# A change to a kernel

A Trainium2 kernel in raw Bass. Each change is traced through the code before it is run; then its result is given, and at the end why.

## The inputs

From the reference program:

~~~python
kernel_name = 'mk_seq_postln_d2_jaxref_r8_7fea7b'
~~~

The reference program's inputs, by name, type and shape:

~~~text
L0_attn_x: float32 [8, 256, 256]
L0_attn_in_proj_w: float32 [768, 256]
L0_attn_in_proj_b: float32 [768]
L0_attn_short_w: float32 [768, 1, 3]
L0_attn_short_b: float32 [768]
L0_attn_mlp_w0: float32 [64, 3]
L0_attn_mlp_b0: float32 [64]
L0_attn_sin_freq: float32 [1, 64]
L0_attn_mlp_w1: float32 [64, 64]
L0_attn_mlp_b1: float32 [64]
L0_attn_mlp_w2: float32 [64, 64]
L0_attn_mlp_b2: float32 [64]
L0_attn_mlp_w3: float32 [256, 64]
L0_attn_filter_bias: float32 [256]
L0_attn_out_proj_w: float32 [256, 256]
L0_attn_out_proj_b: float32 [256]
L0_ffn_W1: float32 [1024, 256]
L0_ffn_W2: float32 [256, 1024]
L0_ffn_W3: float32 [1024, 256]
L1_attn_Wq: float32 [256, 256]
L1_attn_Wk: float32 [256, 64]
L1_attn_Wv: float32 [256, 64]
L1_attn_Wo: float32 [256, 256]
L1_ffn_w_gate: float32 [256, 64]
L1_ffn_w_shared_up: float32 [256, 128]
L1_ffn_w_shared_down: float32 [64, 256]
L1_ffn_w_up: float32 [64, 256, 64]
L1_ffn_w_down: float32 [64, 32, 256]
~~~

## The kernel

This version passes the check below. Parts that the changes do not touch are left out, as marked.

~~~python
from contextlib import ExitStack
import concourse.bass as bass
from concourse import mybir
F32 = mybir.dt.float32
F32R = mybir.dt.float32r
BF16 = mybir.dt.bfloat16
ALU = mybir.AluOpType
ACT = mybir.ActivationFunctionType
AX_X = mybir.AxisListType.X
P = 128
NB, L, D = 8, 256, 256
TOK = NB * L
LT = L // P
DT = D // P
CH = 3 * D // P
FO = 64
HID = 1024
HT = HID // P
HQ, HKV, DH = 16, 4, 16
G = HQ // HKV
QV = HQ * DH + HKV * DH
E, EH, HS = 64, 32, 64
TOPK, CAP = 6, 128
EPT = P // EH
ET = E // EPT
LN_EPS = 1e-5
RMS_EPS = 1.1920929e-07
TWO_PI = 6.283185307179586
TWO_PI_HI = 6.28125
TWO_PI_LO = TWO_PI - TWO_PI_HI
PI_SAFE = 3.1415925
ROUND = 12582912.0
MATS = ["ident", "cos_t", "msin_t", "cos_w", "msin_w", "icos", "imsin", "sumsel", "tri", "ones", "had"]
def mixed_kernel(nc, x, xT, w_in, b_in, short_w, short_b, mlp_w0, mlp_b0, freq, mlp_w1, mlp_b1, mlp_w2, mlp_b2,
                 mlp_w3, filter_bias, w_out, b_out, w1, w3, w2, wqv, wo, wgate, ws_up, ws_down,
                 we_gate, we_val, we_down, mats, decay, pos_emb, expert_sel, out):
    with ExitStack() as ctx:
        def sb(name, shape, dt=F32):
            return ctx.enter_context(nc.sbuf_tensor(name, shape, dt))
        def sem(name):
            return ctx.enter_context(nc.semaphore(name))
        mat = {n: sb("m_" + n, [P, P]) for n in MATS}
        pos_sb = sb("pos_sb", [3, L])
        bin_sb = sb("bin_sb", [P, CH])
        sw = sb("sw", [P, 3, CH])
# ... lines 46 to 50 left out
        m3 = sb("m3", [FO, D])
        mb = sb("mb", [FO, 4])
        fb = sb("fb", [1, D])
        wout = sb("wout", [P, DT, D])
        bout = sb("bout", [P, D])
        wqv_sb = sb("wqv_sb", [P, DT, QV])
        wo_sb = sb("wo_sb", [P, G, D])
        wg_sb = sb("wg_sb", [P, DT, E])
        wsu = sb("wsu", [P, DT, 2 * HS])
        wsd = sb("wsd", [HS, D])
        rms_eps = sb("rms_eps", [P, HQ + HKV])
        mhalf = sb("mhalf", [P, HQ + HKV])
        ln_eps = sb("ln_eps", [P, LT])
        scratch = sb("scratch", [P, 1])
        def views(store, *shapes):
            got, at_word = [], 0
            for shape in shapes:
                n = 1
                for d in shape:
                    n *= d
                piece = store[:, at_word:at_word + n]
                dims = " ".join("abc"[:len(shape)])
                if len(shape) > 1:
                    piece = piece.rearrange(f"p ({dims}) -> p {dims}", **dict(zip("abc", shape)))
                got.append(piece)
                at_word += n
            return got
        store_a = sb("store_a", [P, 2 * DT * E * EH])
        weg, wev = views(store_a, (DT, E * EH), (DT, E * EH))
        win, u, uc, vT, vtok, Vr, Vi, Yr, pr0 = views(
            store_a, (DT, 3 * D), (CH, L + 2), (CH, L), (DT, L), (LT, D), (LT, D), (LT, D), (LT, D), (LT, D))
        store_b = sb("store_b", [P, 2 * DT * HID + HT * D])
        w1_sb, w3_sb, w2_sb = views(store_b, (DT, HID), (DT, HID), (HT, D))
        wed, esel_all = views(store_b, (ET, D), (ET, P))
        esel = esel_all[0:E]
        store_c = sb("store_c", [P, ET * L])
        w2_tmp, _ = views(store_c, (HT, D), (HT, D))
        prob = views(store_c, (HKV, 2 * L), (HKV, 2 * L))
        hT2, = views(store_c, (ET, L))
        xtok = sb("xtok", [P, NB * LT, D])
        xT0 = sb("xT0", [P, DT, TOK])
        x3T = xT0
        gateT = sb("gateT", [E, TOK])
        arg = sb("arg", [FO, L])
        turns = sb("turns", [FO, L])
        hf = sb("hf", [FO, L])
        Kr = sb("Kr", [P, 2, D])
        Ki = sb("Ki", [P, 2, D])
        Yi = sb("Yi", [P, LT, D])
        pr = [pr0] + [sb(f"pr{n}", [P, LT, D]) for n in (1, 2, 3)]
        yx = sb("yx", [P, DT, L])
        lnA, lnA_in = sb("lnA", [P, LT, D]), sb("lnA_in", [P, LT, D])
        x1T = sb("x1T", [P, DT, L])
        th = sb("th", [P, 2, L])
        hT = sb("hT", [P, HT, L])
        lnB, lnB_in = sb("lnB", [P, LT, D]), sb("lnB_in", [P, LT, D])
# ... lines 107 to 113 left out
        QT = sb("QT", [P, HKV, 2, L], F32R)
        KT = sb("KT", [P, HKV, L], F32R)
# ... lines 116 to 119 left out
        lnC, lnC_in = sb("lnC", [P, LT, D]), sb("lnC_in", [P, LT, D])
# ... lines 121 to 128 left out
        before = sb("before", [P, E], BF16)
        onesb = sb("onesb", [P, P], BF16)
        trib = sb("trib", [P, P], BF16)
        wtok = sb("wtok", [P, LT, P])
        stat = {k: sb("stat" + k, [P, LT, 6]) for k in "ABRD"}
        mv = {k: sb("mv" + k, [P, LT, 2]) for k in "ABRD"}
        rstd = {k: sb("rstd" + k, [P, LT]) for k in "ABRD"}
        lnD = lnB
        hs = sb("hs", [HS, L])
        ps = ctx.enter_context(nc.psum_tensor("ps", [P, 8, 512], F32))
        bank = [ps[:, n, :] for n in range(8)]
        s_mat, s_filt, s_wa, s_x, s_xT, s_wb, s_w2l, s_wc, s_wd = (sem("s_" + n) for n in (
            "mat", "filt", "wa", "x", "xT", "wb", "w2l", "wc", "wd"))
        s_out = sem("s_out")
        i_dve, i_pool, i_pe, i_act = (sem("i_" + n) for n in ("dve", "pool", "pe", "act"))
        i_w2 = sem("i_w2")
# ... lines 145 to 150 left out
        names = """a_full a_free a_u a_conv a_vT a_vtok a_Vr a_Yr a_Yi a_yx a_ln a_x1T a_dve a_pool a_var a_rstd a_kept a_Vi a_pool2
                   b_full b_free b_th b_g b_h b_ln b_x2T b_dve b_pool b_var b_rstd b_kept
                   c_qv c_sq c_ms c_rs c_q c_v c_qt c_qtc c_s c_p c_pv c_y c_den c_ssum c_yn c_wo c_ss c_rms c_wod c_tr c_x3
                   c_dve c_pool r_pool r_var r_rstd r_kept r_ln c_lg c_sc c_pick c_pos c_posd c_w c_wtr c_gateT c_before c_cnt c_ql r_dve
                   d_full d_free d_th d_h d_hs d_acc d_accd d_dve d_pool d_var d_rstd d_ln d_act d_g""".split()
        S = {n: sem(n) for n in names}
        class Chain:
            def __init__(self, eng, s, per=None):
                self.eng, self.s, self.per, self.n = eng, s, per, 0
            def begin(self, b):
                if self.n and self.per is None:
                    self.per = self.n
                self.b, self.n = b, 0
            def link(self, ins):
                self.n += 1
                ins.then_inc(self.s, 1)
            def settle(self):
                self.eng.wait_ge(self.s, self.n if self.per is None else self.b * self.per + self.n)
        def at(eng, name, b, k, per):
            eng.wait_ge(S[name], b * per + k)
        def ago(eng, name, b, k, per):
            if not (isinstance(b, int) and b == 0):
                eng.wait_ge(S[name], (b - 1) * per + k)
        def hold():
            nc.vector.memset(scratch[:, :], 0.0)
        def tiles(b):
            return bass.ds(b * LT, LT)
        def toks(b):
            return bass.ds(b * L, L)
        def halves(t):
            return t.rearrange("p (a n) -> p a n", a=2)
        ORDER = """B.up0 R.ln1 A.u0 C.qv R.ln2 B.up1 R.tr A.u1 B.up2 R.logit B.up3 C.q A.u2 B.up4 C.qt A.vT R.route
                   B.up5 A.real B.up6 A.imag B.up7 C.s0 B.down0 C.s1 A.back C.s2 A.out A.ln1 C.s3 C.s4 A.ln2 A.tr
                   C.den B.down1 B.ln1 R.pos C.out C.square B.ln2 B.tr R.weight""".split()
        def layers(eng, steps):
            def turn(a, b, c, r):
                for step in ORDER:
                    n = {"A": a, "B": b, "C": c, "R": r}[step[0]]
                    if n is not None and step in steps:
                        steps[step](n)
            turn(0, None, None, None)
            turn(1, 0, None, None)
            turn(2, 1, 0, None)
            turn(3, 2, 1, 0)
            with eng.Fori(4, NB) as i:
                turn(i, i - 1, i - 2, i - 3)
            turn(None, NB - 1, NB - 2, NB - 3)
            turn(None, None, NB - 1, NB - 2)
            turn(None, None, None, NB - 1)
        def used(eng, name, b, j):
            if j >= 2:
                at(eng, name, b, j - 1, ET + 1)
            else:
                ago(eng, name, b, ET + j, ET + 1)
        def each_batch(eng, step):
            step(0)
            with eng.Fori(1, NB) as b:
                step(b)
        block = ctx.enter_context(nc.Block())
        @block.sync
        def _(sp):
            for n, name in enumerate(MATS):
                sp.dma_start(mat[name][:, :], mats[n]).then_inc(s_mat, 16)
            for dst, src in ((pos_sb[:, :], pos_emb), (m0[:, :], mlp_w0), (m1[:, :], mlp_w1), (m2[:, :], mlp_w2),
                             (m3[:, :], mlp_w3), (mb[:, 0:1], mlp_b0), (mb[:, 1:2], mlp_b1), (mb[:, 2:3], mlp_b2),
                             (mb[:, 3:4], freq), (fb[:, :], filter_bias), (decay_sb[:, :, :], decay)):
                sp.dma_start(dst, src).then_inc(s_filt, 16)
            sp.dma_start(w2_sb[:, :, :], w2).then_inc(s_w2l, 16)
            for dst, src in ((w1_sb, w1), (w3_sb, w3)):
                sp.dma_start(dst[:, :, :], src).then_inc(s_wb, 16)
            for dst, src in ((wqv_sb[:, :, :], wqv), (wo_sb[:, :, :], wo), (wg_sb[:, :, :], wgate)):
                sp.dma_start(dst, src).then_inc(s_wc, 16)
            for dst, src in ((wsu[:, :, :], ws_up), (wsd[:, :], ws_down)):
                sp.dma_start(dst, src).then_inc(s_wd, 16)
            at(sp, "a_full", NB - 1, 9, 9)
            for dst, src in ((weg, we_gate), (wev, we_val)):
                sp.dma_start(dst, src).then_inc(s_wd, 16)
            at(sp, "b_full", NB - 1, 9, 10)
            for dst, src in ((esel, expert_sel), (wed, we_down)):
                sp.dma_start(dst, src).then_inc(s_wd, 16)
            with sp.Fori(0, NB) as b:
                at(sp, "d_ln", b, 2, 2)
                sp.dma_start(out[:, tiles(b), :], lnD[:, :, :]).then_inc(s_out, 16)
            sp.wait_ge(s_out, 16 * NB)
        @block.scalar
        def _(act):
            act.dma_start(xT0[:, :, :], xT).then_inc(s_xT, 16)
            for dst, src in ((win[:, :, :], w_in), (bin_sb[:, :], b_in), (sw[:, :, :], short_w),
                             (sbias[:, :], short_b), (wout[:, :, :], w_out), (bout[:, :], b_out)):
                act.dma_start(dst, src).then_inc(s_wa, 16)
            act.dma_start(xtok[:, :, :], x).then_inc(s_x, 16)
            for k in range(3):
                act.wait_ge(i_dve, 6 * (k + 1))
# ... lines 244 to 255 left out
            def a_vtok(b):
                at(act, "a_full", b, 4, 9)
                nc.scalar.activation(vtok[:, :, :], halves(bank[0]), ACT.Copy).then_inc(S["a_vtok"], 1)
# ... lines 259 to 268 left out
            def b_th(b, h):
                at(act, "b_full", b, h + 1, 10)
                if h >= 2:
                    at(act, "b_g", b, h - 1, 8)
                else:
                    ago(act, "b_g", b, h + 7, 8)
                nc.scalar.activation(th[:, h % 2, :], bank[1 + h % 2][:, 0:L], ACT.Tanh, scale=0.5)\
                    .then_inc(S["b_th"], 1)
# ... lines 277 to 302 left out
            def c_exp(b, n):
                at(act, "c_s", b, n + 1, 4)
                if n >= 2:
                    at(act, "c_pv", b, n - 1, 4)
                else:
                    ago(act, "c_pv", b, n + 3, 4)
                for h in range(0, HKV, 2):
                    last = nc.scalar.activation(prob[n % 2][:, h:h + 2, :], ps[:, 3 + h:5 + h, :], ACT.Exp)
                last.then_inc(S["c_p"], 1)
# ... lines 312 to 327 left out
            def c_gateT(b):
                at(act, "c_wtr", b, 1, 1)
                nc.scalar.activation(gateT[:, toks(b)], bank[7][0:E, 0:L], ACT.Copy).then_inc(S["c_gateT"], 1)
            layers(act, {"A.u0": lambda b: a_u(b, 0), "A.u1": lambda b: a_u(b, 1), "A.u2": lambda b: a_u(b, 2),
                         "A.vT": a_vtok, "A.real": lambda b: a_spec(b, 0), "A.imag": lambda b: a_spec(b, 1),
                         "A.tr": a_x1T, "B.tr": b_x2T, "C.qv": c_sq, "C.qt": c_qtc, "C.square": c_ss,
                         "R.tr": c_x3, "R.logit": c_sc, "R.weight": c_gateT,
                         **{f"B.up{h}": lambda b, h=h: b_th(b, h) for h in range(HT)},
                         **{f"C.s{n}": lambda b, n=n: c_exp(b, n) for n in range(4)}})
            at(act, "b_g", NB - 1, 8, 8)
            def d_gates(b):
                for j in range(ET + 1):
                    at(act, "d_full", b, j + 1, ET + 1)
                    used(act, "d_g", b, j)
                    n = P if j < ET else HS
                    nc.scalar.activation(th[0:n, j % 2, :], bank[2 * (j % 2)][0:n, 0:L], ACT.Tanh, scale=0.5)\
                        .then_inc(S["d_th"], 1)
            each_batch(act, d_gates)
        @block.tensor
        def _(pe):
            mm, tr = nc.tensor.matmul, nc.tensor.transpose
            ident = mat["ident"]
            pe.wait_ge(s_mat, 16 * len(MATS))
            pe.wait_ge(s_filt, 16 * 11)
            mm(bank[0][0:FO, 0:L], m0[:, :], pos_sb[:, :], start=True, stop=True).then_inc(i_pe, 1)
            pe.wait_ge(i_act, 1)
# ... lines 354 to 426 left out
            def b_up(b, h):
                if h == 0:
                    at(pe, "a_x1T", b, 1, 1)
                if h >= 2:
                    at(pe, "b_h", b, h - 1, 8)
                elif h == 0:
                    ago(pe, "b_free", b, 1, 1)
                else:
                    ago(pe, "b_x2T", b, 1, 1)
                for q, w in enumerate((w1_sb, w3_sb)):
                    for c in range(DT):
                        last = mm(halves(bank[1 + h % 2])[:, q, :], w[:, c, h * P:(h + 1) * P], x1T[:, c, :],
                                  start=c == 0, stop=c == DT - 1)
                last.then_inc(S["b_full"], 1)
# ... lines 441 to 539 left out
            def s_then_pv(n):
                def step(b):
                    if n < 4:
                        c_s(b, n)
                    if n:
                        c_pv(b, n - 1)
                return step
# ... lines 547 to 551 left out
                        "R.tr": c_tr, "R.logit": c_lg, "R.pos": c_pos, "R.weight": c_wtr,
                        **{f"B.up{h}": lambda b, h=h: b_up(b, h) for h in range(HT)},
                        **{f"C.s{n}": s_then_pv(n) for n in range(5)}})
            pe.wait_ge(s_wd, 16 * 6)
            at(pe, "c_gateT", NB - 1, 1, 1)
            at(pe, "c_wod", NB - 1, 1, 1)
            def down(b, j):
                at(pe, "d_h", b, j + 1, ET + 1)
                if j == 0:
                    ago(pe, "d_accd", b, 1, 1)
                for t in range(LT):
                    h = hT2[:, j, t * P:(t + 1) * P] if j < ET else hs[:, t * P:(t + 1) * P]
                    w = wed[:, j, :] if j < ET else wsd[:, :]
                    last = mm(bank[4 + t][:, 0:D], h, w, start=j == 0, stop=j == ET)
                if j == ET:
                    last.then_inc(S["d_acc"], 1)
            def d_experts(b):
                for j in range(ET + 1):
                    if j >= 2:
                        down(b, j - 2)
                    else:
                        used(pe, "d_h", b, j)
                    o = halves(bank[2 * (j % 2)])
                    if j < ET:
                        for q, w in enumerate((weg, wev)):
                            for c in range(DT):
                                mm(o[:, q, :], w[:, c, j * P:(j + 1) * P], x3T[:, c, toks(b)],
                                   start=c == 0, stop=c == DT - 1)
                        last = mm(bank[1 + 2 * (j % 2)][:, 0:L], esel[:, j, :], gateT[:, toks(b)],
                                  start=True, stop=True)
                    else:
                        for q in range(2):
                            for c in range(DT):
                                last = mm(o[0:HS, q, :], wsu[:, c, (1 - q) * HS:(2 - q) * HS], x3T[:, c, toks(b)],
                                          start=c == 0, stop=c == DT - 1)
                    last.then_inc(S["d_full"], 1)
                down(b, ET - 1)
                down(b, ET)
            each_batch(pe, d_experts)
        @block.vector
        def _(dve):
            V = nc.vector
            setup = Chain(dve, i_dve)
            setup.begin(0)
            dve.wait_ge(s_filt, 16 * 11)
            for k in range(3):
                dve.wait_ge(i_pe, k + 1)
# ... lines 599 to 701 left out
            def b_h(b, h):
                ch = chains["B"]
                if h == 0:
                    ch.begin(b)
                    ago(dve, "b_full", b, 9, 10)
                at(dve, "b_th", b, h + 1, 8)
                o = halves(bank[1 + h % 2])
                V.scalar_tensor_tensor(out=hT[:, h, :], in0=th[:, h % 2, :], scalar=1.0, in1=o[:, 0, :],
                                       op0=ALU.add, op1=ALU.mult).then_inc(S["b_g"], 1)
                at(dve, "b_g", b, h + 1, 8)
                V.tensor_tensor(hT[:, h, :], hT[:, h, :], o[:, 1, :], ALU.mult).then_inc(S["b_h"], 1)
# ... lines 713 to 760 left out
            def c_y(b, p):
                at(dve, "c_pv", b, 2 * p + 2, 4)
                if p == 0:
                    ago(dve, "c_wo", b, 1, 1)
                V.tensor_copy(yT[:, 2 * p:2 * p + 2, :], halves(bank[7])).then_inc(S["c_y"], 1)
# ... lines 766 to 836 left out
                         "C.s4": lambda b: c_y(b, 1), "C.den": c_yn, "C.square": c_ln,
                         "R.ln1": r_ln, "R.ln2": r_ln2, "R.route": c_route, "R.pos": c_w,
                         **{f"B.up{h}": lambda b, h=h: b_h(b, h) for h in range(HT)}})
            at(dve, "r_kept", NB - 1, 1, 1)
            def d_hidden(b):
                for j in range(ET + 1):
                    at(dve, "d_th", b, j + 1, ET + 1)
                    n = P if j < ET else HS
                    o = halves(bank[2 * (j % 2)])
                    h = hT2[:, j, :] if j < ET else hs[:, :]
                    if j == 0:
                        ago(dve, "d_acc", b, 1, 1)
                    V.scalar_tensor_tensor(out=h, in0=th[0:n, j % 2, :], scalar=1.0, in1=o[0:n, 0, :],
                                           op0=ALU.add, op1=ALU.mult).then_inc(S["d_g"], 1)
                    at(dve, "d_g", b, j + 1, ET + 1)
                    if j < ET:
                        V.tensor_tensor(h, h, o[:, 1, :], ALU.mult).then_inc(S["d_dve"], 1)
                        at(dve, "d_dve", b, j + 1, ET + LT)
                        V.tensor_tensor(h, h, bank[1 + 2 * (j % 2)][:, 0:L], ALU.mult).then_inc(S["d_h"], 1)
                    else:
                        V.scalar_tensor_tensor(out=h, in0=h, scalar=0.5, in1=o[0:HS, 1, :],
                                               op0=ALU.mult, op1=ALU.mult).then_inc(S["d_h"], 1)
                at(dve, "d_acc", b, 1, 1)
                for t in range(LT):
                    last = V.tensor_tensor(lnC_in[:, t, :], bank[4 + t][:, 0:D],
                                           xtok[:, bass.ds(b * LT + t, 1), :].rearrange("p o d -> p (o d)"), ALU.add)
                last.then_inc(S["d_accd"], 1)
                at(dve, "d_accd", b, 1, 1)
                for t in range(LT):
                    V.bn_stats(stat["D"][:, t, :], lnC_in[:, t, :]).then_inc(S["d_dve"], 1)
                at(dve, "d_dve", b, ET + LT, ET + LT)
                hold()
                for t in range(LT):
                    last = V.bn_aggr(mv["D"][:, t, :], stat["D"][:, t, :])
                last.then_inc(S["d_var"], 1)
                at(dve, "d_var", b, 1, 1)
                at(dve, "d_rstd", b, 1, 1)
                if not (isinstance(b, int) and b == 0):
                    dve.wait_ge(s_out, 16 * b)
                for t in range(LT):
                    V.tensor_scalar(lnD[:, t, :], lnC_in[:, t, :], mv["D"][:, t, 0:1], rstd["D"][:, t:t + 1],
                                    ALU.subtract, ALU.mult).then_inc(S["d_ln"], 1)
            each_batch(dve, d_hidden)
        @block.gpsimd
        def _(pool):
            Gp = nc.gpsimd
            pool.wait_ge(s_mat, 16 * len(MATS))
            Gp.tensor_copy(onesb[:, :], mat["ones"][:, :])
            Gp.tensor_copy(trib[:, :], mat["tri"][:, :])
# ... lines 886 to 911 left out
            def rstd_of(key, b):
                k = key.lower()
                at(pool, k + "_var", b, 1, 1)
                ago(pool, k + "_ln", b, 2, 2)
                Gp.tensor_tensor(out=rstd[key][:, :], in0=mv[key][:, :, 1], in1=ln_eps[:, :], op=ALU.add)\
                    .then_inc(S[k + "_pool"], 1)
                at(pool, k + "_pool", b, 1, 1)
                Gp.tensor_tensor(out=rstd[key][:, :], in0=rstd[key][:, :], in1=mhalf[:, 0:LT], op=ALU.pow)\
                    .then_inc(S[k + "_rstd"], 1)
# ... lines 921 to 944 left out
            def a_rows(b):
                keep("A", b, lnA)
            def b_rows(b):
                keep("B", b, lnB)
# ... lines 949 to 965 left out
            def r_rows(b):
                keep("R", b, lnC)
            def c_before(b):
# ... lines 969 to 972 left out
                Gp.tensor_tensor(out=before[:, :], in0=before[:, :], in1=picked[:, 1, :], op=ALU.add)\
                    .then_inc(S["c_before"], 1)
            layers(pool, {"A.imag": a_Yi, "A.ln1": lambda b: rstd_of("A", b), "A.ln2": a_rows,
                          "B.ln1": lambda b: rstd_of("B", b), "B.ln2": b_rows, "C.qv": c_rs, "C.square": c_rows,
                          "R.ln1": lambda b: rstd_of("R", b), "R.ln2": r_rows, "R.pos": c_before})
            def d_power(b):
                at(pool, "d_var", b, 1, 1)
                ago(pool, "d_ln", b, 2, 2)
                Gp.tensor_tensor(out=rstd["D"][:, :], in0=mv["D"][:, :, 1], in1=ln_eps[:, :], op=ALU.add)\
                    .then_inc(S["d_pool"], 1)
                at(pool, "d_pool", b, 1, 1)
                Gp.tensor_tensor(out=rstd["D"][:, :], in0=rstd["D"][:, :], in1=mhalf[:, 0:LT], op=ALU.pow)\
                    .then_inc(S["d_rstd"], 1)
            each_batch(pool, d_power)
def kernel(**inputs):
    import math
    import numpy as np
# ... lines 990 to 992 left out
    v = {n: np.asarray(a) for n, a in inputs.items()}
    def rows(a):
        return a.reshape(-1, P, a.shape[-1]).transpose(1, 0, 2)
    wo = v["L1_attn_Wo"].reshape(HKV, 2, 2, DH, D).transpose(0, 3, 2, 1, 4).reshape(HKV, DH, G, D)
    wo_pad = np.zeros((HKV, 32, G, D), wo.dtype)
    wo_pad[:, :DH] = wo
    up = v["L1_ffn_w_up"].transpose(1, 0, 2)
    x = v["L0_attn_x"].reshape(TOK, D)
    laid = {
        "x": rows(x), "xT": rows(x.T),
# ... lines 1003 to 1010 left out
        "w1": rows(v["L0_ffn_W1"].T), "w3": rows(v["L0_ffn_W3"].T), "w2": rows(v["L0_ffn_W2"].T),
        "wqv": rows(np.concatenate([v["L1_attn_Wq"], v["L1_attn_Wv"]], axis=1)),
        "wo": wo_pad.reshape(P, G, D), "wgate": rows(v["L1_ffn_w_gate"]),
        "ws_up": rows(v["L1_ffn_w_shared_up"]), "ws_down": v["L1_ffn_w_shared_down"],
        "we_gate": rows(up[:, :, :EH].reshape(D, E * EH)), "we_val": rows(up[:, :, EH:].reshape(D, E * EH)),
        "we_down": rows(v["L1_ffn_w_down"].reshape(E * EH, D)),
    }
    t, k = np.arange(P, dtype=np.float64), np.arange(P, dtype=np.float64) + 0.5
    angle = 2 * np.pi / L * t[:, None] * k[None, :]
# ... lines 1020 to 1034 left out
    laid["mats"] = np.stack([square[m] for m in MATS]).astype(np.float32)
    laid["pos_emb"] = np.stack([pos, np.cos(ang), -np.sin(ang)]).astype(np.float32)
    laid["decay"] = rows(np.exp(-pos[:, None] * deltas[None, :]).astype(np.float32))
    e = np.arange(E)[:, None, None]
    laid["expert_sel"] = (e == EPT * np.arange(ET)[None, :, None] + n[None, None, :] // EH).astype(np.float32)
    order = ["x", "xT", "w_in", "b_in", "short_w", "short_b", "mlp_w0", "mlp_b0", "freq", "mlp_w1", "mlp_b1",
             "mlp_w2", "mlp_b2", "mlp_w3", "filter_bias", "w_out", "b_out", "w1", "w3", "w2", "wqv", "wo", "wgate",
             "ws_up", "ws_down", "we_gate", "we_val", "we_down", "mats", "decay", "pos_emb", "expert_sel"]
    arrays, args = {}, []
    for name in order:
        a = np.ascontiguousarray(laid[name])
        arrays["in_" + name] = a
        args.append(nc.dram_tensor("in_" + name, a.shape, mybir.dt.from_np(a.dtype), kind="ExternalInput").ap())
    out = nc.dram_tensor("out_0", (TOK, D), F32, kind="ExternalOutput").ap()
# ... lines 1049 to 1052 left out
~~~

## The check

Each version is built for the chip and then run in the instruction-level simulator with its race detector on. The run must end, and the outputs must be finite and agree with the reference within bounds. A version can fail by a data race, a semaphore race, a deadlock, NaN or inf, wrong values, a read of memory that it has not written, or a refusal by the build. The simulator fills memory that was never written with NaN and refuses most reads of bytes that still belong to an earlier tile.

## Change 1, to the kernel above

~~~diff
--- before.py
+++ after.py
@@ -30,15 +30,42 @@
 TWO_PI_LO = TWO_PI - TWO_PI_HI
 PI_SAFE = 3.1415925
 ROUND = 12582912.0
+EW = 3 * D + P
+STAGES = 7
+SLOTS = 5
 MATS = ["ident", "cos_t", "msin_t", "cos_w", "msin_w", "icos", "imsin", "sumsel", "tri", "ones", "had"]
 def mixed_kernel(nc, x, xT, w_in, b_in, short_w, short_b, mlp_w0, mlp_b0, freq, mlp_w1, mlp_b1, mlp_w2, mlp_b2,
-                 mlp_w3, filter_bias, w_out, b_out, w1, w3, w2, wqv, wo, wgate, ws_up, ws_down,
-                 we_gate, we_val, we_down, mats, decay, pos_emb, expert_sel, out):
+                 mlp_w3, filter_bias, w_out, b_out, w1, w3, w2, wqv, wo, wgate,
+                 mats, decay, pos_emb, wexp, out):
     with ExitStack() as ctx:
+        layers_memory = ExitStack()
         def sb(name, shape, dt=F32):
+            return layers_memory.enter_context(nc.sbuf_tensor(name, shape, dt))
+        def keep_sb(name, shape, dt=F32):
             return ctx.enter_context(nc.sbuf_tensor(name, shape, dt))
         def sem(name):
             return ctx.enter_context(nc.semaphore(name))
+        xtok = keep_sb("xtok", [P, NB * LT, D])
+        xT0 = keep_sb("xT0", [P, DT, TOK])
+        x3T = xT0
+        gateT = keep_sb("gateT", [E, TOK])
+        mhalf = keep_sb("mhalf", [P, HQ + HKV])
+        ln_eps = keep_sb("ln_eps", [P, LT])
+        scratch = keep_sb("scratch", [P, 1])
+        stat = {k: keep_sb("stat" + k, [P, LT, 6]) for k in "ABRD"}
+        mv = {k: keep_sb("mv" + k, [P, LT, 2]) for k in "ABRD"}
+        rstd = {k: keep_sb("rstd" + k, [P, LT]) for k in "ABRD"}
+        win = sb("win", [P, DT, 3 * D])
+        u = sb("u", [P, CH, L + 2])
+        uc = sb("uc", [P, CH, L])
+        vT = sb("vT", [P, DT, L])
+        vtok, Vr, Vi, Yr, Yi = (sb(n, [P, LT, D]) for n in ("vtok", "Vr", "Vi", "Yr", "Yi"))
+        pr = [sb(f"pr{n}", [P, LT, D]) for n in range(4)]
+        Kr = sb("Kr", [P, 2, D])
+        Ki = sb("Ki", [P, 2, D])
+        yx = sb("yx", [P, DT, L])
+        lnA, lnA_in = sb("lnA", [P, LT, D]), sb("lnA_in", [P, LT, D])
+        wout = sb("wout", [P, DT, D])
         mat = {n: sb("m_" + n, [P, P]) for n in MATS}
         pos_sb = sb("pos_sb", [3, L])
         bin_sb = sb("bin_sb", [P, CH])
@@ -51,17 +78,11 @@
         m3 = sb("m3", [FO, D])
         mb = sb("mb", [FO, 4])
         fb = sb("fb", [1, D])
-        wout = sb("wout", [P, DT, D])
         bout = sb("bout", [P, D])
         wqv_sb = sb("wqv_sb", [P, DT, QV])
         wo_sb = sb("wo_sb", [P, G, D])
         wg_sb = sb("wg_sb", [P, DT, E])
-        wsu = sb("wsu", [P, DT, 2 * HS])
-        wsd = sb("wsd", [HS, D])
         rms_eps = sb("rms_eps", [P, HQ + HKV])
-        mhalf = sb("mhalf", [P, HQ + HKV])
-        ln_eps = sb("ln_eps", [P, LT])
-        scratch = sb("scratch", [P, 1])
         def views(store, *shapes):
             got, at_word = [], 0
             for shape in shapes:
@@ -75,31 +96,13 @@
                 got.append(piece)
                 at_word += n
             return got
-        store_a = sb("store_a", [P, 2 * DT * E * EH])
-        weg, wev = views(store_a, (DT, E * EH), (DT, E * EH))
-        win, u, uc, vT, vtok, Vr, Vi, Yr, pr0 = views(
-            store_a, (DT, 3 * D), (CH, L + 2), (CH, L), (DT, L), (LT, D), (LT, D), (LT, D), (LT, D), (LT, D))
-        store_b = sb("store_b", [P, 2 * DT * HID + HT * D])
-        w1_sb, w3_sb, w2_sb = views(store_b, (DT, HID), (DT, HID), (HT, D))
-        wed, esel_all = views(store_b, (ET, D), (ET, P))
-        esel = esel_all[0:E]
-        store_c = sb("store_c", [P, ET * L])
+        w1_sb, w3_sb, w2_sb = sb("w1_sb", [P, DT, HID]), sb("w3_sb", [P, DT, HID]), sb("w2_sb", [P, HT, D])
+        store_c = sb("store_c", [P, 2 * HT * D])
         w2_tmp, _ = views(store_c, (HT, D), (HT, D))
         prob = views(store_c, (HKV, 2 * L), (HKV, 2 * L))
-        hT2, = views(store_c, (ET, L))
-        xtok = sb("xtok", [P, NB * LT, D])
-        xT0 = sb("xT0", [P, DT, TOK])
-        x3T = xT0
-        gateT = sb("gateT", [E, TOK])
         arg = sb("arg", [FO, L])
         turns = sb("turns", [FO, L])
         hf = sb("hf", [FO, L])
-        Kr = sb("Kr", [P, 2, D])
-        Ki = sb("Ki", [P, 2, D])
-        Yi = sb("Yi", [P, LT, D])
-        pr = [pr0] + [sb(f"pr{n}", [P, LT, D]) for n in (1, 2, 3)]
-        yx = sb("yx", [P, DT, L])
-        lnA, lnA_in = sb("lnA", [P, LT, D]), sb("lnA_in", [P, LT, D])
         x1T = sb("x1T", [P, DT, L])
         th = sb("th", [P, 2, L])
         hT = sb("hT", [P, HT, L])
@@ -130,15 +133,24 @@
         onesb = sb("onesb", [P, P], BF16)
         trib = sb("trib", [P, P], BF16)
         wtok = sb("wtok", [P, LT, P])
-        stat = {k: sb("stat" + k, [P, LT, 6]) for k in "ABRD"}
-        mv = {k: sb("mv" + k, [P, LT, 2]) for k in "ABRD"}
-        rstd = {k: sb("rstd" + k, [P, LT]) for k in "ABRD"}
-        lnD = lnB
-        hs = sb("hs", [HS, L])
+        layers_memory.close()
+        def d_sb(name, shape, dt=F32):
+            return keep_sb("mix_" + name, shape, dt)
+        stage = d_sb("stage", [P, STAGES, EW])
+        whi = d_sb("whi", [P, ET + 1, EW], F32R)
+        wlo = d_sb("wlo", [P, ET + 1, 3 * D], F32R)
+        xhi = d_sb("xhi", [P, DT, L], F32R)
+        xlo = d_sb("xlo", [P, DT, L], F32R)
+        ghl = d_sb("ghl", [P, L], F32R)
+        dth = d_sb("dth", [P, SLOTS, L])
+        dh = d_sb("dh", [P, SLOTS, L])
+        hhi = d_sb("hhi", [P, SLOTS, L], F32R)
+        hlo = d_sb("hlo", [P, SLOTS, L], F32R)
+        lnD, lnD_in = d_sb("lnD", [P, LT, D]), d_sb("lnD_in", [P, LT, D])
         ps = ctx.enter_context(nc.psum_tensor("ps", [P, 8, 512], F32))
         bank = [ps[:, n, :] for n in range(8)]
-        s_mat, s_filt, s_wa, s_x, s_xT, s_wb, s_w2l, s_wc, s_wd = (sem("s_" + n) for n in (
-            "mat", "filt", "wa", "x", "xT", "wb", "w2l", "wc", "wd"))
+        s_mat, s_filt, s_wa, s_x, s_xT, s_wb, s_w2l, s_wc, s_we = (sem("s_" + n) for n in (
+            "mat", "filt", "wa", "x", "xT", "wb", "w2l", "wc", "we"))
         s_out = sem("s_out")
         i_dve, i_pool, i_pe, i_act = (sem("i_" + n) for n in ("dve", "pool", "pe", "act"))
         i_w2 = sem("i_w2")
@@ -152,7 +164,7 @@
                    b_full b_free b_th b_g b_h b_ln b_x2T b_dve b_pool b_var b_rstd b_kept
                    c_qv c_sq c_ms c_rs c_q c_v c_qt c_qtc c_s c_p c_pv c_y c_den c_ssum c_yn c_wo c_ss c_rms c_wod c_tr c_x3
                    c_dve c_pool r_pool r_var r_rstd r_kept r_ln c_lg c_sc c_pick c_pos c_posd c_w c_wtr c_gateT c_before c_cnt c_ql r_dve
-                   d_full d_free d_th d_h d_hs d_acc d_accd d_dve d_pool d_var d_rstd d_ln d_act d_g""".split()
+                   d_full d_th d_g d_dve d_h d_hh d_hl d_down d_xh d_x d_wh d_w d_accd d_pool d_var d_rstd d_ln d_stat""".split()
         S = {n: sem(n) for n in names}
         class Chain:
             def __init__(self, eng, s, per=None):
@@ -197,15 +209,27 @@
             turn(None, NB - 1, NB - 2, NB - 3)
             turn(None, None, NB - 1, NB - 2)
             turn(None, None, None, NB - 1)
-        def used(eng, name, b, j):
-            if j >= 2:
-                at(eng, name, b, j - 1, ET + 1)
-            else:
-                ago(eng, name, b, ET + j, ET + 1)
+        TILES = ET + 1
+        def slot(j):
+            return j % (SLOTS - 1) if j < ET else SLOTS - 1
+        def layers_through(eng):
+            at(eng, "c_gateT", NB - 1, 1, 1)
+            at(eng, "c_w", NB - 1, 1, 1)
+            at(eng, "r_kept", NB - 1, 1, 1)
+            at(eng, "c_before", NB - 1, 1, 1)
         def each_batch(eng, step):
             step(0)
             with eng.Fori(1, NB) as b:
                 step(b)
+        def at_first(b):
+            return isinstance(b, int) and b == 0
+        def h_free(eng, b, j):
+            if j == ET:
+                ago(eng, "d_down", b, TILES, TILES)
+            elif j < SLOTS - 1:
+                ago(eng, "d_down", b, j + ET - SLOTS + 2, TILES)
+            else:
+                at(eng, "d_down", b, j - SLOTS + 2, TILES)
         block = ctx.enter_context(nc.Block())
         @block.sync
         def _(sp):
@@ -220,18 +244,16 @@
                 sp.dma_start(dst[:, :, :], src).then_inc(s_wb, 16)
             for dst, src in ((wqv_sb[:, :, :], wqv), (wo_sb[:, :, :], wo), (wg_sb[:, :, :], wgate)):
                 sp.dma_start(dst, src).then_inc(s_wc, 16)
-            for dst, src in ((wsu[:, :, :], ws_up), (wsd[:, :], ws_down)):
-                sp.dma_start(dst, src).then_inc(s_wd, 16)
             at(sp, "a_full", NB - 1, 9, 9)
-            for dst, src in ((weg, we_gate), (wev, we_val)):
-                sp.dma_start(dst, src).then_inc(s_wd, 16)
-            at(sp, "b_full", NB - 1, 9, 10)
-            for dst, src in ((esel, expert_sel), (wed, we_down)):
-                sp.dma_start(dst, src).then_inc(s_wd, 16)
+            at(sp, "a_kept", NB - 1, 1, 1)
+            for j in range(TILES):
+                if j >= STAGES:
+                    sp.wait_ge(S["d_w"], j - STAGES + 1)
+                sp.dma_start(stage[:, j % STAGES, :], wexp[j]).then_inc(s_we, 16)
             with sp.Fori(0, NB) as b:
                 at(sp, "d_ln", b, 2, 2)
                 sp.dma_start(out[:, tiles(b), :], lnD[:, :, :]).then_inc(s_out, 16)
-            sp.wait_ge(s_out, 16 * NB)
+            sp.wait_ge(s_out, 16 * (NB + 1))
         @block.scalar
         def _(act):
             act.dma_start(xT0[:, :, :], xT).then_inc(s_xT, 16)
@@ -334,15 +356,49 @@
                          "R.tr": c_x3, "R.logit": c_sc, "R.weight": c_gateT,
                          **{f"B.up{h}": lambda b, h=h: b_th(b, h) for h in range(HT)},
                          **{f"C.s{n}": lambda b, n=n: c_exp(b, n) for n in range(4)}})
-            at(act, "b_g", NB - 1, 8, 8)
-            def d_gates(b):
-                for j in range(ET + 1):
-                    at(act, "d_full", b, j + 1, ET + 1)
-                    used(act, "d_g", b, j)
-                    n = P if j < ET else HS
-                    nc.scalar.activation(th[0:n, j % 2, :], bank[2 * (j % 2)][0:n, 0:L], ACT.Tanh, scale=0.5)\
-                        .then_inc(S["d_th"], 1)
-            each_batch(act, d_gates)
+            layers_through(act)
+            def d_split_w(j):
+                act.wait_ge(s_we, 16 * (j + 1))
+                nc.scalar.activation(whi[:, j, :], stage[:, j % STAGES, :], ACT.Copy).then_inc(S["d_wh"], 1)
+            def d_xhi(b):
+                if not at_first(b):
+                    at(act, "d_full", b - 1, TILES, TILES)
+                nc.scalar.activation(ghl[0:E, :], gateT[:, toks(b)], ACT.Copy)
+                nc.scalar.activation(xhi[:, :, :], x3T[:, :, toks(b)], ACT.Copy).then_inc(S["d_xh"], 1)
+            def d_tanh(b, j):
+                at(act, "d_full", b, j + 1, TILES)
+                if j < SLOTS - 1 or j == ET:
+                    ago(act, "d_g", b, j + ET - SLOTS + 2 if j < ET else TILES, TILES)
+                else:
+                    at(act, "d_g", b, j - SLOTS + 2, TILES)
+                g = halves(bank[2 * (j % 2)] if j < ET else bank[7])[:, 0, :]
+                nc.scalar.activation(dth[:, slot(j), :], g, ACT.Tanh, scale=0.5).then_inc(S["d_th"], 1)
+            def d_hhi(b, j):
+                at(act, "d_h", b, j + 1, TILES)
+                h_free(act, b, j)
+                nc.scalar.activation(hhi[:, slot(j), :], dh[:, slot(j), :], ACT.Copy).then_inc(S["d_hh"], 1)
+            def d_act(b):
+                if at_first(b):
+                    d_split_w(0)
+                d_xhi(b)
+                if at_first(b):
+                    d_split_w(1)
+                    d_split_w(2)
+                else:
+                    d_tanh(b - 1, ET)
+                    d_hhi(b - 1, ET - 1)
+                for j in range(ET):
+                    d_tanh(b, j)
+                    if j:
+                        d_hhi(b, j - 1)
+                    elif not at_first(b):
+                        d_hhi(b - 1, ET)
+                    if at_first(b) and j + 3 < TILES:
+                        d_split_w(j + 3)
+            each_batch(act, d_act)
+            d_tanh(NB - 1, ET)
+            d_hhi(NB - 1, ET - 1)
+            d_hhi(NB - 1, ET)
         @block.tensor
         def _(pe):
             mm, tr = nc.tensor.matmul, nc.tensor.transpose
@@ -552,42 +608,53 @@
                         "R.tr": c_tr, "R.logit": c_lg, "R.pos": c_pos, "R.weight": c_wtr,
                         **{f"B.up{h}": lambda b, h=h: b_up(b, h) for h in range(HT)},
                         **{f"C.s{n}": s_then_pv(n) for n in range(5)}})
-            pe.wait_ge(s_wd, 16 * 6)
-            at(pe, "c_gateT", NB - 1, 1, 1)
-            at(pe, "c_wod", NB - 1, 1, 1)
+            layers_through(pe)
+            def up(b, j):
+                if at_first(b):
+                    pe.wait_ge(S["d_w"], j + 1)
+                if j == 0:
+                    at(pe, "d_x", b, 1, 1)
+                if j == ET:
+                    ago(pe, "d_h", b, TILES, TILES)
+                elif j >= 2:
+                    at(pe, "d_h", b, j - 1, TILES)
+                else:
+                    ago(pe, "d_h", b, ET - 1 + j, TILES)
+                o = halves(bank[2 * (j % 2)] if j < ET else bank[7])
+                for q in range(2):
+                    for c in range(DT):
+                        cols = slice(q * D + c * P, q * D + (c + 1) * P)
+                        for n, (w, v) in enumerate(((wlo, xhi), (whi, xhi), (whi, xlo))):
+                            last = mm(o[:, q, :], w[:, j, cols], v[:, c, :], start=c + n == 0,
+                                      stop=c == DT - 1 and n == 2)
+                if j < ET:
+                    last = mm(bank[1 + 2 * (j % 2)][:, 0:L], whi[:, j, 3 * D:EW], ghl[:, :], start=True, stop=True)
+                last.then_inc(S["d_full"], 1)
             def down(b, j):
-                at(pe, "d_h", b, j + 1, ET + 1)
+                at(pe, "d_hh", b, j + 1, TILES)
+                at(pe, "d_hl", b, j + 1, TILES)
                 if j == 0:
                     ago(pe, "d_accd", b, 1, 1)
                 for t in range(LT):
-                    h = hT2[:, j, t * P:(t + 1) * P] if j < ET else hs[:, t * P:(t + 1) * P]
-                    w = wed[:, j, :] if j < ET else wsd[:, :]
-                    last = mm(bank[4 + t][:, 0:D], h, w, start=j == 0, stop=j == ET)
-                if j == ET:
-                    last.then_inc(S["d_acc"], 1)
-            def d_experts(b):
-                for j in range(ET + 1):
-                    if j >= 2:
-                        down(b, j - 2)
-                    else:
-                        used(pe, "d_h", b, j)
-                    o = halves(bank[2 * (j % 2)])
-                    if j < ET:
-                        for q, w in enumerate((weg, wev)):
-                            for c in range(DT):
-                                mm(o[:, q, :], w[:, c, j * P:(j + 1) * P], x3T[:, c, toks(b)],
-                                   start=c == 0, stop=c == DT - 1)
-                        last = mm(bank[1 + 2 * (j % 2)][:, 0:L], esel[:, j, :], gateT[:, toks(b)],
-                                  start=True, stop=True)
-                    else:
-                        for q in range(2):
-                            for c in range(DT):
-                                last = mm(o[0:HS, q, :], wsu[:, c, (1 - q) * HS:(2 - q) * HS], x3T[:, c, toks(b)],
-                                          start=c == 0, stop=c == DT - 1)
-                    last.then_inc(S["d_full"], 1)
-                down(b, ET - 1)
-                down(b, ET)
-            each_batch(pe, d_experts)
+                    rows = slice(t * P, (t + 1) * P)
+                    for n, (h, w) in enumerate(((hhi, whi), (hhi, wlo), (hlo, whi))):
+                        last = mm(bank[4 + t][:, 0:D], h[:, slot(j), rows], w[:, j, 2 * D:3 * D],
+                                  start=j + n == 0, stop=j == ET and n == 2)
+                last.then_inc(S["d_down"], 1)
+            def d_pe(b):
+                if not at_first(b):
+                    down(b - 1, ET - 3)
+                    down(b - 1, ET - 2)
+                for j in range(ET):
+                    if j >= 3:
+                        down(b, j - 3)
+                    elif j and not at_first(b):
+                        down(b - 1, ET - 2 + j)
+                    up(b, j)
+                up(b, ET)
+            each_batch(pe, d_pe)
+            for j in range(ET - 3, TILES):
+                down(NB - 1, j)
         @block.vector
         def _(dve):
             V = nc.vector
@@ -837,46 +904,88 @@
                          "C.s4": lambda b: c_y(b, 1), "C.den": c_yn, "C.square": c_ln,
                          "R.ln1": r_ln, "R.ln2": r_ln2, "R.route": c_route, "R.pos": c_w,
                          **{f"B.up{h}": lambda b, h=h: b_h(b, h) for h in range(HT)}})
-            at(dve, "r_kept", NB - 1, 1, 1)
-            def d_hidden(b):
-                for j in range(ET + 1):
-                    at(dve, "d_th", b, j + 1, ET + 1)
-                    n = P if j < ET else HS
-                    o = halves(bank[2 * (j % 2)])
-                    h = hT2[:, j, :] if j < ET else hs[:, :]
-                    if j == 0:
-                        ago(dve, "d_acc", b, 1, 1)
-                    V.scalar_tensor_tensor(out=h, in0=th[0:n, j % 2, :], scalar=1.0, in1=o[0:n, 0, :],
-                                           op0=ALU.add, op1=ALU.mult).then_inc(S["d_g"], 1)
-                    at(dve, "d_g", b, j + 1, ET + 1)
-                    if j < ET:
-                        V.tensor_tensor(h, h, o[:, 1, :], ALU.mult).then_inc(S["d_dve"], 1)
-                        at(dve, "d_dve", b, j + 1, ET + LT)
-                        V.tensor_tensor(h, h, bank[1 + 2 * (j % 2)][:, 0:L], ALU.mult).then_inc(S["d_h"], 1)
-                    else:
-                        V.scalar_tensor_tensor(out=h, in0=h, scalar=0.5, in1=o[0:HS, 1, :],
-                                               op0=ALU.mult, op1=ALU.mult).then_inc(S["d_h"], 1)
-                at(dve, "d_acc", b, 1, 1)
-                for t in range(LT):
-                    last = V.tensor_tensor(lnC_in[:, t, :], bank[4 + t][:, 0:D],
+            layers_through(dve)
+            V.memset(scratch[:, :], 0.0).then_inc(s_out, 16)
+            def d_rest_w(j):
+                dve.wait_ge(S["d_wh"], j + 1)
+                V.tensor_tensor(wlo[:, j, :], stage[:, j % STAGES, 0:3 * D], whi[:, j, 0:3 * D].bitcast(F32),
+                                ALU.subtract).then_inc(S["d_w"], 1)
+            def d_xlo(b):
+                at(dve, "d_xh", b, 1, 1)
+                V.tensor_tensor(ghl[E:P, :], gateT[:, toks(b)], ghl[0:E, :].bitcast(F32), ALU.subtract)
+                V.tensor_tensor(xlo[:, :, :], x3T[:, :, toks(b)], xhi[:, :, :].bitcast(F32), ALU.subtract)\
+                    .then_inc(S["d_x"], 1)
+            def d_hidden(b, j):
+                at(dve, "d_th", b, j + 1, TILES)
+                if j == ET:
+                    ago(dve, "d_hl", b, TILES, TILES)
+                    ago(dve, "d_hh", b, TILES, TILES)
+                elif j < SLOTS - 1:
+                    ago(dve, "d_hl", b, j + ET - SLOTS + 2, TILES)
+                    ago(dve, "d_hh", b, j + ET - SLOTS + 2, TILES)
+                else:
+                    at(dve, "d_hl", b, j - SLOTS + 2, TILES)
+                    at(dve, "d_hh", b, j - SLOTS + 2, TILES)
+                o = halves(bank[2 * (j % 2)] if j < ET else bank[7])
+                h = dh[:, slot(j), :]
+                V.scalar_tensor_tensor(out=h, in0=dth[:, slot(j), :], scalar=1.0, in1=o[:, 0, :],
+                                       op0=ALU.add, op1=ALU.mult).then_inc(S["d_g"], 1)
+                at(dve, "d_g", b, j + 1, TILES)
+                if j < ET:
+                    V.tensor_tensor(h, h, o[:, 1, :], ALU.mult).then_inc(S["d_dve"], 1)
+                    at(dve, "d_dve", b, j + 1, ET)
+                    V.tensor_tensor(h, h, bank[1 + 2 * (j % 2)][:, 0:L], ALU.mult).then_inc(S["d_h"], 1)
+                else:
+                    V.scalar_tensor_tensor(out=h, in0=h, scalar=0.5, in1=o[:, 1, :],
+                                           op0=ALU.mult, op1=ALU.mult).then_inc(S["d_h"], 1)
+            def d_sum(b):
+                at(dve, "d_down", b, TILES, TILES)
+                for t in range(LT):
+                    last = V.tensor_tensor(lnD_in[:, t, :], bank[4 + t][:, 0:D],
                                            xtok[:, bass.ds(b * LT + t, 1), :].rearrange("p o d -> p (o d)"), ALU.add)
                 last.then_inc(S["d_accd"], 1)
+            def d_stats(b):
                 at(dve, "d_accd", b, 1, 1)
                 for t in range(LT):
-                    V.bn_stats(stat["D"][:, t, :], lnC_in[:, t, :]).then_inc(S["d_dve"], 1)
-                at(dve, "d_dve", b, ET + LT, ET + LT)
+                    last = V.bn_stats(stat["D"][:, t, :], lnD_in[:, t, :])
+                last.then_inc(S["d_stat"], 1)
+                at(dve, "d_stat", b, 1, 1)
                 hold()
                 for t in range(LT):
                     last = V.bn_aggr(mv["D"][:, t, :], stat["D"][:, t, :])
                 last.then_inc(S["d_var"], 1)
+            def d_norm(b):
                 at(dve, "d_var", b, 1, 1)
                 at(dve, "d_rstd", b, 1, 1)
-                if not (isinstance(b, int) and b == 0):
-                    dve.wait_ge(s_out, 16 * b)
-                for t in range(LT):
-                    V.tensor_scalar(lnD[:, t, :], lnC_in[:, t, :], mv["D"][:, t, 0:1], rstd["D"][:, t:t + 1],
+                dve.wait_ge(s_out, 16 * (b + 1))
+                for t in range(LT):
+                    V.tensor_scalar(lnD[:, t, :], lnD_in[:, t, :], mv["D"][:, t, 0:1], rstd["D"][:, t:t + 1],
                                     ALU.subtract, ALU.mult).then_inc(S["d_ln"], 1)
-            each_batch(dve, d_hidden)
+            def d_dve(b):
+                if at_first(b):
+                    d_rest_w(0)
+                d_xlo(b)
+                if at_first(b):
+                    d_rest_w(1)
+                    d_rest_w(2)
+                else:
+                    d_hidden(b - 1, ET)
+                for j in range(ET):
+                    d_hidden(b, j)
+                    if at_first(b) and j + 3 < TILES:
+                        d_rest_w(j + 3)
+                    if not at_first(b):
+                        if j == 1:
+                            d_sum(b - 1)
+                        elif j == 2:
+                            d_stats(b - 1)
+                        elif j == 4:
+                            d_norm(b - 1)
+            each_batch(dve, d_dve)
+            d_hidden(NB - 1, ET)
+            d_sum(NB - 1)
+            d_stats(NB - 1)
+            d_norm(NB - 1)
         @block.gpsimd
         def _(pool):
             Gp = nc.gpsimd
@@ -975,15 +1084,28 @@
             layers(pool, {"A.imag": a_Yi, "A.ln1": lambda b: rstd_of("A", b), "A.ln2": a_rows,
                           "B.ln1": lambda b: rstd_of("B", b), "B.ln2": b_rows, "C.qv": c_rs, "C.square": c_rows,
                           "R.ln1": lambda b: rstd_of("R", b), "R.ln2": r_rows, "R.pos": c_before})
+            layers_through(pool)
+            def d_hlo(b, j):
+                at(pool, "d_hh", b, j + 1, TILES)
+                Gp.tensor_tensor(out=hlo[:, slot(j), :], in0=dh[:, slot(j), :], in1=hhi[:, slot(j), :].bitcast(F32),
+                                 op=ALU.subtract).then_inc(S["d_hl"], 1)
             def d_power(b):
                 at(pool, "d_var", b, 1, 1)
-                ago(pool, "d_ln", b, 2, 2)
                 Gp.tensor_tensor(out=rstd["D"][:, :], in0=mv["D"][:, :, 1], in1=ln_eps[:, :], op=ALU.add)\
                     .then_inc(S["d_pool"], 1)
                 at(pool, "d_pool", b, 1, 1)
                 Gp.tensor_tensor(out=rstd["D"][:, :], in0=rstd["D"][:, :], in1=mhalf[:, 0:LT], op=ALU.pow)\
                     .then_inc(S["d_rstd"], 1)
-            each_batch(pool, d_power)
+            def d_pool(b):
+                if not at_first(b):
+                    d_hlo(b - 1, ET)
+                for j in range(ET):
+                    d_hlo(b, j)
+                    if j == 2 and not at_first(b):
+                        d_power(b - 1)
+            each_batch(pool, d_pool)
+            d_hlo(NB - 1, ET)
+            d_power(NB - 1)
 def kernel(**inputs):
     import math
     import numpy as np
@@ -996,7 +1118,19 @@
     wo = v["L1_attn_Wo"].reshape(HKV, 2, 2, DH, D).transpose(0, 3, 2, 1, 4).reshape(HKV, DH, G, D)
     wo_pad = np.zeros((HKV, 32, G, D), wo.dtype)
     wo_pad[:, :DH] = wo
-    up = v["L1_ffn_w_up"].transpose(1, 0, 2)
+    up = v["L1_ffn_w_up"]
+    n = np.arange(P)
+    wexp = np.zeros((ET + 1, P, EW), up.dtype)
+    for q, part in enumerate((up[:, :, :EH], up[:, :, EH:])):
+        a = part.reshape(ET, EPT, DT, P, EH).transpose(0, 3, 2, 1, 4)
+        wexp[:ET, :, q * D:(q + 1) * D] = a.reshape(ET, P, D)
+    wexp[:ET, :, 2 * D:3 * D] = v["L1_ffn_w_down"].reshape(ET, P, D)
+    wexp[:ET, :, 3 * D:] = n[None, :, None] % E == EPT * np.arange(ET)[:, None, None] + n[None, None, :] // EH
+    shared = v["L1_ffn_w_shared_up"].reshape(DT, P, 2, HS)
+    for q in range(2):
+        for c in range(DT):
+            wexp[ET, :, q * D + c * P:q * D + c * P + HS] = shared[c, :, 1 - q]
+    wexp[ET, :HS, 2 * D:3 * D] = v["L1_ffn_w_shared_down"]
     x = v["L0_attn_x"].reshape(TOK, D)
     laid = {
         "x": rows(x), "xT": rows(x.T),
@@ -1011,9 +1145,7 @@
         "w1": rows(v["L0_ffn_W1"].T), "w3": rows(v["L0_ffn_W3"].T), "w2": rows(v["L0_ffn_W2"].T),
         "wqv": rows(np.concatenate([v["L1_attn_Wq"], v["L1_attn_Wv"]], axis=1)),
         "wo": wo_pad.reshape(P, G, D), "wgate": rows(v["L1_ffn_w_gate"]),
-        "ws_up": rows(v["L1_ffn_w_shared_up"]), "ws_down": v["L1_ffn_w_shared_down"],
-        "we_gate": rows(up[:, :, :EH].reshape(D, E * EH)), "we_val": rows(up[:, :, EH:].reshape(D, E * EH)),
-        "we_down": rows(v["L1_ffn_w_down"].reshape(E * EH, D)),
+        "wexp": wexp,
     }
     t, k = np.arange(P, dtype=np.float64), np.arange(P, dtype=np.float64) + 0.5
     angle = 2 * np.pi / L * t[:, None] * k[None, :]
@@ -1035,11 +1167,9 @@
     laid["mats"] = np.stack([square[m] for m in MATS]).astype(np.float32)
     laid["pos_emb"] = np.stack([pos, np.cos(ang), -np.sin(ang)]).astype(np.float32)
     laid["decay"] = rows(np.exp(-pos[:, None] * deltas[None, :]).astype(np.float32))
-    e = np.arange(E)[:, None, None]
-    laid["expert_sel"] = (e == EPT * np.arange(ET)[None, :, None] + n[None, None, :] // EH).astype(np.float32)
     order = ["x", "xT", "w_in", "b_in", "short_w", "short_b", "mlp_w0", "mlp_b0", "freq", "mlp_w1", "mlp_b1",
              "mlp_w2", "mlp_b2", "mlp_w3", "filter_bias", "w_out", "b_out", "w1", "w3", "w2", "wqv", "wo", "wgate",
-             "ws_up", "ws_down", "we_gate", "we_val", "we_down", "mats", "decay", "pos_emb", "expert_sel"]
+             "mats", "decay", "pos_emb", "wexp"]
     arrays, args = {}, []
     for name in order:
         a = np.ascontiguousarray(laid[name])
~~~

### Trace

1. The diff in order.
- Constants: `EW = 896`, `STAGES = 7`, `SLOTS = 5`. Arguments: `wexp` replaces seven weight inputs.
- Allocation: `keep_sb` tensors first, layer tensors in `layers_memory`, which is closed, then `mix_` tensors over the same bytes.
- Semaphores: `s_we` for `s_wd`; new d_ names.
- Helpers: `slot`, `layers_through`, `at_first`, `h_free`; `used` goes.
- SP: 17 loads into `stage`; final `s_out` wait raised by 16.
- ACT: splits, tanh and `hhi`. PE: three-product matmuls on banks 0, 2, 4, 5 and 7, a single one on banks 1 and 3. DVE: remainders, hidden, sum, norm. Pool: `hlo`, `d_power`.
- Host: packing of `wexp`.

2. Does it fit? Kept: 16384 + 16384 + 8192 + 80 + 8 + 4 + 192 + 64 + 32 = 41340 bytes. Mix: `stage` 7*896*4 = 25088; `whi` 17*896*4 = 60928; `wlo` 17*768*4 = 52224; `xhi`, `xlo` 4096; `ghl` 1024; four slot buffers of 5120 = 20480; `lnD`, `lnD_in` 4096; in all 167936. The sum is 209276 against about 208 KiB. Rounding each small tensor to 32 bytes adds under 300. The layer phase shrinks: the A views take 30768 where `store_a` took 32768, and `wsu`, `wsd`, `hs` are gone. Space suffices.

3. Which layer bytes does `stage` cover before the layers end? `win` 6144, `u` 6192, `uc` 6144, `vT` 2048 end at 20544, with the start of `uc` rounded up to 32 bytes; then `vtok`, `Vr`, and 448 bytes of `Vi` reach 25088. All belong to A. SP waits `at(sp, "a_full", NB - 1, 9, 9)` and `a_kept`, at the end of A's last batch. The body of `keep` is left out, but `a_full` at 72 already guarded these same buffers in the old store. No unguarded byte is visible.

4. Do the other new tensors overwrite live layer data? Each compute engine calls `layers_through`, waiting for `c_gateT`, `c_w`, `r_kept`, `c_before` of batch 7. `c_gateT` is ACT's last step and waits `c_wtr`, PE's last. `c_before` is Pool's last, `c_w` DVE's last step. The increments inside `c_w` are left out; the printed waits cover the last step of every engine.

5. The weight stream. SP, with no wait for j = 0 to 6:
`sp.dma_start(stage[:, j % STAGES, :], wexp[j]).then_inc(s_we, 16)`.
ACT: `act.wait_ge(s_we, 16 * (j + 1))` and then reads `stage[:, j % STAGES, :]`.
For j = 0 the wait is for 16, with seven loads possibly in flight on one semaphore. Could 16 come from anything other than load 0? Each load spans 128 partitions, so 16 SDMA engines each add 1 as they finish their share. Nothing stops engine 0 from adding its 1 for load 1 before engine 15 adds its 1 for load 0: then 15 + 1 = 16 and ACT passes while eight partitions of slot 0 are unfilled. The Trainium skill's DMA page describes exactly this case: a wait at 16*(k+1) can pass early when two in-flight DMAs share a semaphore, and it asks for one semaphore per in-flight slot. Being on one SP queue does not help, since completion is not FIFO per issuing engine.

6. Does another line close it? The only throttle is `sp.wait_ge(S["d_w"], j - STAGES + 1)` from j = 7. At j = 7 it needs `d_w` at 1, which frees slot 0, but loads 1 to 6 may still be in flight. At the last, j = 16, it needs 10, so loads 10 to 15 may be outstanding. ACT's wait for j = 10 is at 176, which a share of load 11 can help fill. Does ACT reach the wait only after all seven loads are done? `layers_through(act)` orders it after the layers, not after any `s_we` load. `d_rest_w` waits only `d_wh`, so DVE inherits the doubt. The older loads shown use one full-total wait, such as `s_mat` at 16 * 11 and `s_filt` at 16 * 11; a total cannot be met early, while this intermediate target can. The suspicion stands.

7. `s_out` now receives 16 from `V.memset(scratch[:, :], 0.0).then_inc(s_out, 16)` as well as the stores. Can they be confused? `d_norm(0)` waits 16, which only the memset can have given, since the first store needs `d_ln` from that norm. For b = 1 the target 32 needs store 0; store 1 follows `d_ln` of b = 1. One store is in flight at a time, so these waits are unambiguous; the end target 144 is 9 * 16.

8. Slots. `slot(j)` is j % 4 for experts and 4 for the shared tile. `d_tanh(0, 4)` waits `d_g` 1, freeing slot 0. `d_hidden(0, 4)` waits `d_hl` and `d_hh` at 1. `h_free` for j = 4 waits `d_down` 1. At b = 1, j = 0 the target is 13, so tile 12, slot 0, is done. With b = 1 in the loop, `d_tanh(b - 1, ET)` computes (b-2)*17+17 = 0 and passes. Pool's `hlo` overwrite inherits `h_free` through `d_hh`. Reuse holds.

9. Banks and progress. Up tiles alternate 0/1 and 2/3, tile 16 uses 7, accumulation uses 4 and 5. `up(0, 2)` waits `d_h` 1; `up(1, 0)` waits 15, tile 14, the last user of bank 0. `down(b, 0)` comes at j = 3 and waits `d_accd(b - 1)`, which DVE gives after `d_hidden(b, 1)`. That needs `up(b, 1)` and `down(b - 1, 16)`, both earlier on PE. `d_norm(b - 1)` at j = 4 needs `d_power`, after `d_hlo(b, 2)`. No cycle appears.

10. Operands and values. `ghl[E:P, :]` takes two inputs both starting at partition 0, so the differing-quadrant rule is not touched. Selector rows `n % E` sum hi and lo gate rows. Shared columns use `1 - q`, matching the old `(1 - q) * HS`; unused columns are zero. The dropped `ago(pool, "d_ln", ...)` is covered: `d_norm(b-2)` precedes `d_stats(b-1)`, whose `d_var` Pool awaits.

11. Weighing: space, overlay, slots, banks and values hold on the printed lines. The one fault is `s_we`: up to seven concurrent loads count into one semaphore with waits at intermediate multiples of 16, so different increments can meet a wait. A semaphore race is the expected first report; if the simulator treats loads of one queue as finishing in order, the version would pass.

Verdict before the run: it fails with a semaphore race (chance of passing: 24 in 100).

### Result

The version failed with a semaphore race.

~~~text
SemaphoreRace: Activation (I-745) waits for semaphore $108 s_we >= 16, which can be met by SP (I-82) (incremented it to 16) and also by SP (I-88) (incremented it to 112): on hardware the wait may pass after either.
~~~

## Trying a fix

Step 5 found it: Activation (I-745) is the wait of `d_split_w(0)` for `s_we >= 16`; SP (I-82) is load 0, and SP (I-88), reaching 112 = 7 * 16, is load 6. Each of the `STAGES` slots needs its own semaphore, counted by its own loads.

~~~diff
--- before.py
+++ after.py
@@ -150,6 +150,7 @@
         ps = ctx.enter_context(nc.psum_tensor("ps", [P, 8, 512], F32))
         bank = [ps[:, n, :] for n in range(8)]
-        s_mat, s_filt, s_wa, s_x, s_xT, s_wb, s_w2l, s_wc, s_we = (sem("s_" + n) for n in (
-            "mat", "filt", "wa", "x", "xT", "wb", "w2l", "wc", "we"))
+        s_mat, s_filt, s_wa, s_x, s_xT, s_wb, s_w2l, s_wc = (sem("s_" + n) for n in (
+            "mat", "filt", "wa", "x", "xT", "wb", "w2l", "wc"))
+        s_we = [sem(f"s_we{n}") for n in range(STAGES)]
         s_out = sem("s_out")
         i_dve, i_pool, i_pe, i_act = (sem("i_" + n) for n in ("dve", "pool", "pe", "act"))
@@ -250,5 +251,5 @@
                 if j >= STAGES:
                     sp.wait_ge(S["d_w"], j - STAGES + 1)
-                sp.dma_start(stage[:, j % STAGES, :], wexp[j]).then_inc(s_we, 16)
+                sp.dma_start(stage[:, j % STAGES, :], wexp[j]).then_inc(s_we[j % STAGES], 16)
             with sp.Fori(0, NB) as b:
                 at(sp, "d_ln", b, 2, 2)
@@ -359,5 +360,5 @@
             layers_through(act)
             def d_split_w(j):
-                act.wait_ge(s_we, 16 * (j + 1))
+                act.wait_ge(s_we[j % STAGES], 16 * (j // STAGES + 1))
                 nc.scalar.activation(whi[:, j, :], stage[:, j % STAGES, :], ACT.Copy).then_inc(S["d_wh"], 1)
             def d_xhi(b):
~~~

Load j is the (j // STAGES + 1)-th on its slot's semaphore. Load j + 7 is issued only after `d_w` reaches j + 1, which follows ACT's wait for load j, so no uncounted increment can meet that wait. Six more semaphores should fit, and no SBUF bytes are added. The remaining risk is a fault hidden behind this report, in the overlay or in a left-out line; the printed slot and bank waits appear complete. Chance of passing: 84 in 100.

The patched version passed the check.

The run confirms that one semaphore per stage slot removes the report, and that none of the checks finds a further fault; the patched version was not run on a chip. The patch cures the fault: each wait counts loads of its own slot, with only one of them in flight. All seven slots can still load at once, so no overlap is given up, at the price of six more semaphores.

## Why change 1 failed

The rule comes from the message and from the Trainium skill's DMA page: each load's engines finish separately, so two loads in flight must not share a semaphore if a wait counts one of them and not the other, and the uncounted load's increments are ordered neither after the wait nor after the increments that it counts. Before the change the six `s_wd` loads shared one too, but PE waited once, for the total `16 * 6`. A chip could compute wrong values: the page reports stale partitions from such sharing on trn2, and ACT could split unfilled weights (not run here).

The trace in hindsight. The forecast before the run was right. Steps 5 and 6 decided it. One statement is false: step 1 says that `wexp` replaces seven weight inputs, but the diff removes six, `ws_up`, `ws_down`, `we_gate`, `we_val`, `we_down` and `expert_sel`. Nothing in the verdict rests on that count. Step 3 rested on the left-out body of `keep`, step 4 on that of `c_w`. The patched version keeps those lines, which settles both doubts for the simulator.

To carry over. When a change streams several DMA loads through a ring of slots, check for each wait below the final total that no load which it does not count can be in flight on the same semaphore together with a load that it counts.
